# A change to a kernel

A Trainium2 kernel in raw Bass. Each change is traced through the code before it is run; then its result is given, and at the end why.

## The inputs

From the reference program:

~~~python
kernel_name = 'mk_gnn_resnorm_d4_gnn_r64_6934a2'
~~~

The reference program's inputs, by name, type and shape:

~~~text
x: float32 [100000, 64]
src: int32 [50000]
dst: int32 [50000]
edge_weight: float32 [50000]
edge_weight1: float32 [50000, 1]
L0_gnn_W0: float32 [6, 64, 128]
L0_gnn_b0: float32 [128]
L0_gnn_W1: float32 [6, 128, 64]
L0_gnn_b1: float32 [64]
L1_gnn_W_sl: float32 [64, 64]
L1_gnn_b_sl: float32 [64]
L1_gnn_W_sr: float32 [64, 64]
L1_gnn_Wg_l: float32 [64, 256]
L1_gnn_bg_l: float32 [256]
L1_gnn_Wg_r: float32 [64, 256]
L1_gnn_bg_r: float32 [256]
L1_gnn_att: float32 [4, 64]
L1_gnn_b_gat: float32 [64]
L1_gnn_gamma: float32 [64]
L1_gnn_beta: float32 [64]
L2_gnn_W: float32 [64, 64]
L2_gnn_root: float32 [64, 64]
L2_gnn_bias: float32 [64]
L3_gnn_W: float32 [64, 256]
L3_gnn_att_src: float32 [4, 64]
L3_gnn_att_dst: float32 [4, 64]
L3_gnn_bias: float32 [256]
L3_gnn_dense_w: float32 [256, 64]
L3_gnn_dense_b: float32 [64]
~~~

## The kernel

This version passes the check below. Parts that the changes do not touch are left out, as marked.

~~~python
import concourse.bass as bass
from concourse import mybir
from concourse.alu_op_type import AluOpType as ALU
from contextlib import ExitStack
F32 = mybir.dt.float32
I32 = mybir.dt.int32
ACT = mybir.ActivationFunctionType
AX = mybir.AxisListType
N = 100000
E = 50000
D = 64
HID = 128
HOPS = 5
HEADS = 4
P = 128
T = 391
C = T + 1
K8 = 8
NG = C // K8
# ... lines 20 to 24 left out
XL = D + HEADS
RING = 6
# ... lines 27 to 36 left out
        self.handle, self.base = handle, base
    def __call__(self, n):
        return self.handle, self.base + n
class Paced:
    def __init__(self, steps):
        self.steps = steps
        self.number = next(steps, None)
    def to(self, n):
        while self.number is not None and self.number < n:
            self.number = next(self.steps, None)
    def end(self):
        self.to(1 << 30)
class Staggered:
    def __init__(self, chains, apart):
        self.chains, self.apart = [Paced(c) for c in chains], apart
    def to(self, n):
        while True:
            at = [(c.number + i * self.apart, i) for i, c in enumerate(self.chains) if c.number is not None]
            if not at or min(at)[0] >= n:
                return
            c = self.chains[min(at)[1]]
            c.to(c.number + 1)
# ... lines 59 to 68 left out
def bass_gnn_resnorm(nc, x, src, dst, edge_weight, edge_weight1, W0, b0, W1, b1, W_sl, b_sl, W_sr, Wg_l, bg_l,
# ... lines 70 to 73 left out
    def sem(name, total):
        if name not in handles:
            handles[name], counted[name] = nc.alloc_semaphore(name), 0
        s = Sem(handles[name], counted[name])
        counted[name] += total
        return s
    def dram(name, shape, dt=F32):
        return nc.dram_tensor(name, shape, dt, kind="Internal").ap()
    def sb(ctx, name, shape, dt=F32):
        named[name] = named.get(name, 0) + 1
        return ctx.enter_context(nc.sbuf_tensor(f"{name}_{named[name]}", shape, dt))
    x66 = dram("x_with_place", (N * XW // 2, 2))
# ... lines 86 to 91 stand in the diff
    hh, x3 = (dram(n, (CB + RP, XL)) for n in ("h_sage", "x3"))
    srows = dram("head_sums", (RP, W4))
    hs_t = dram("source_features", (RP, D))
    PS = [stack.enter_context(nc.psum_tensor(f"bank{b}", [P, 512], F32)) for b in range(8)]
    ident = sb(stack, "ident", [P, P])
# ... lines 97 to 99 left out
    dsti = sb(stack, "dst_index", [P, C], I32)
# ... lines 101 to 118 left out
    wts = {}
    for n in ("bd_sl", "bd_sr", "bd_gmean", "bd_l2w", "bd_l2root", "bd_l3", "center", "mean"):
        wts[n] = sb(stack, n, [P, P])
# ... lines 122 to 125 left out
        wts[n] = sb(stack, n, shape)
# ... lines 127 to 129 left out
    def weights():
        chain, loaded, spread = sem("chain", 67), sem("weights_loaded", 0), sem("weights_spread", 0)
        with ExitStack() as ctx:
# ... lines 133 to 153 left out
            turned = sb(ctx, "turned", [P, P])
# ... lines 155 to 327 left out
    class Work:
        def __init__(self, ctx, tag, steps, rounds, banks, names, outs, held=None, loads=1, wide=()):
            lanes = len(banks)
            self.steps, self.rounds, self.bank, self.held = steps, rounds, banks, held
            self.mine = [sum(l in self.lanes(r) for r in range(rounds)) for l in range(lanes)]
            self.chain = [sem(f"{tag}_chain{l}", steps * n) for l, n in enumerate(self.mine)]
            self.loaded = [sem(f"{tag}_loaded{l}", 16 * loads * n) for l, n in enumerate(self.mine)]
            self.stored = [[sem(f"{tag}_stored{b}{l}", 16 * k * n) for l, n in enumerate(self.mine)]
                           for b, k in enumerate(outs)]
            self.outs = outs
            self.buf = {n: [sb(ctx, f"{tag}_{n}{l}", [P, 512]) for l in range(lanes)] for n in names}
            self.out = [[sb(ctx, f"{tag}_out{b}{l}", [P, K8 * (XL if b in wide else D)]) for l in range(lanes)]
                        for b in range(len(outs))]
        def lanes(self, r):
            n = len(self.bank)
            return range(n) if self.held is None else range(min(n, self.held - n * r))
        def at(self, r, l, n):
            return self.chain[l](r * self.steps + n)
        def n(self, r, n):
            return r * self.steps + n
        def b(self, name, l):
            return self.buf[name][l][:, :]
# ... lines 350 to 371 left out
    def unturn_sync(e, W, r, n, b, to):
        yield W.n(r, n)
        for l in W.lanes(r):
            e.wait_ge(*W.at(r, l, n))
            table, rows_ = to(l, r)
            e.dma_start(table, W.out[b][l][0:rows_, :]).then_inc(W.stored[b][l].handle, 16)
    def unturn_parts_tensor(e, W, r, n, name, w):
        yield W.n(r, n)
        for l in W.lanes(r):
            e.wait_ge(*W.at(r, l, n))
            for q in range(4):
                two = W.buf[name][l][:, q * P:(q + 1) * P]
# ... lines 384 to 386 left out
    def unturn_parts_vector(e, W, r, n, b, keep=None):
        yield W.n(r, n + 1)
        for l in W.lanes(r):
            e.wait_ge(*W.at(r, l, n + 1))
            e.wait_ge(*W.stored[b][l](16 * r * W.outs[b]))
            to = W.out[b][l][:].rearrange("p (k d) -> p k d", d=XL)
# ... lines 393 to 443 left out
            e.tensor_tensor(W.b(o, l), c, W.b("tmp", l), ALU.mult).then_inc(W.chain[l].handle, 1)
# ... lines 445 to 519 left out
            yield from turn_tensor(e, W, r, U5, piece(W, "xT"))
# ... lines 521 to 554 left out
    ring, of_first, weighted, sums = [], [], [], []
# ... lines 556 to 561 left out
    def columns(tab, g, base=0):
        return tab[base:base + RP, :].rearrange("(p c) d -> p c d", c=C)[:, g * K8:(g + 1) * K8, :]
    def in_slots(n, per):
        return [sum(per(g) for g in range(i, NG, n)) for i in range(n)]
    class Stage:
        def __init__(self, table, top, index, weight, kind, k=0):
# ... lines 568 to 579 left out
        def rows_of(self, g):
            lo = 2 if self.placed else 0
            return ring[g % RING][:, 0:tiles(g), lo:lo + D]
        def ended(self, g):
            return self.fixed(1) if g == NG - 1 else self.summed((g + 1) * K8)
    def gather(e, tab, index, into, top):
        return e.indirect_dma_start(out=into, out_offset=None, in_=tab,
                                    in_offset=bass.IndirectOffsetOnAxis(ap=index, axis=0), bounds_check=top,
                                    oob_is_err=False)
# ... lines 589 to 598 left out
    def stage_tensor(e, st, g, before):
        if g == 0 and before is not None:
            e.wait_ge(*before.fixed(1))
        n = tiles(g) * D
        e.wait_ge(*st.fed(g + 1))
        e.matmul(heads_bank[:, 0:n], ident[:], of_first[g % 2][:].rearrange("p k d -> p (k d)")[:, 0:n],
                 start=g == 0, stop=False).then_inc(st.headed.handle, 1)
    def carry_tensor(e, st, s):
        e.wait_ge(*st.summed(T))
        e.matmul(heads_bank[:, 0:D], link[:], s[:, K8 - 2, :], start=False, stop=True).then_inc(st.carried.handle, 1)
    def feed_vector(e, st, g, wd=None):
# ... lines 610 to 612 left out
        rows_ = st.rows_of(g)
# ... lines 614 to 637 left out
    def fix_vector(e, st, s):
        e.wait_ge(*st.carried(1))
        e.tensor_reduce(s[:, K8 - 1, :], heads_bank[:, :].rearrange("p (k d) -> p d k", d=D), AX.X,
                        ALU.add).then_inc(st.fixed.handle, 1)
    MEAN_LANES = 3
    MEAN_STEPS = {"h": 20, "x3": 15}
# ... lines 644 to 657 left out
    def mean_tensor(e, W, st, kind):
        n = ROWS_OUT[kind]
        for j in range(W.rounds):
            yield from turn_tensor(e, W, j, 0, piece(W, "raw1"), True)
            yield W.n(j, 2)
            e.wait_ge(*st.added(MEAN_LANES * j + W.place + 1))
# ... lines 664 to 666 left out
                yield from unturn_parts_tensor(e, W, j, n, "aT", "lpair")
# ... lines 668 to 671 left out
                yield from unturn_parts_tensor(e, W, j, n, "aT", "g3pair")
# ... lines 673 to 690 left out
    def own_tensor(e, W, r, n):
        for a in range(2):
            half, m = slice(a * D, (a + 1) * D), n + 6 * a
# ... lines 694 to 727 left out
    def own_vector(e, W, r, n):
        for a in range(2):
            yield W.n(r, n + 6 * a + 5)
            for l in W.lanes(r):
                e.wait_ge(*W.at(r, l, n + 6 * a + 5))
                e.tensor_copy(W.keep_own(r, l)[:, a::2, :], W.bank[l][1][:, 0:4 * HEADS].rearrange("p (q h) -> p q h", h=HEADS)
                              ).then_inc(W.chain[l].handle, 1)
    def paced_sums(e, st, g, s, s_before, steps, lo, hi):
        for k in range(tiles(g)):
            sum_vector(e, st, g, k, s, s_before)
            steps.to(lo + (hi - lo) * (k + 1) // K8)
        if g == NG - 1:
            fix_vector(e, st, s)
    def mean_steps(of, lanes):
        return Staggered([of(W) for W in lanes], lanes[0].steps / MEAN_LANES)
    def mean_due(W, slot, part):
        return (slot + part - 1.2) * W.steps / MEAN_LANES
    def means_sync(e, lanes, kind, tab, into):
        steps = mean_steps(lambda W: mean_sync(e, W, kind, into), lanes)
        for g in range(NG):
            mean_load(e, lanes, tab, g)
            steps.to(mean_due(lanes[0], g - 1, 0))
# ... lines 750 to 752 left out
    def means_tensor(e, st, lanes, kind):
        steps = mean_steps(lambda W: mean_tensor(e, W, st, kind), lanes)
        for g in range(NG):
            if g:
                stage_tensor(e, st, g - 1, None)
            steps.to(mean_due(lanes[0], g, 0))
        stage_tensor(e, st, NG - 1, None)
        carry_tensor(e, st, sums[(NG - 1) % 3])
        steps.end()
    def means_vector(e, st, lanes, kind):
        steps = mean_steps(lambda W: mean_vector(e, W, kind), lanes)
        for g in range(NG):
            r, W = g // MEAN_LANES, lanes[g % MEAN_LANES]
# ... lines 766 to 768 left out
            paced_sums(e, st, g, sums[g % 3], sums[(g - 1) % 3], steps, mean_due(W, g, 0), mean_due(W, g, g < NG - 1))
            e.wait_ge(*st.ended(g))
            if r:
                e.wait_ge(*W.at(r - 1, 0, 3))
            e.tensor_tensor(W.buf["raw2"][0][:].rearrange("p (k d) -> p k d", k=K8), sums[g % 3][:],
                            over(rcnt[:, g * K8:(g + 1) * K8], D), ALU.mult).then_inc(st.added.handle, 1)
        steps.end()
    def main():
        with ExitStack() as ctx:
            stage_buffers(ctx)
            wd = sb(ctx, "w_times_dis", [P, C])
# ... lines 780 to 796 stand in the diff
            tails, heads, cf, cb, hr, dn, contn = (small[:, 0:2], small[:, 2:4], small[:, 5:7], small[:, 7:9],
                                                   small[:, 10:11], small[:, 11:12], small[:, 12:13])
# ... lines 799 to 801 left out
            iot = [a.bitcast(I32) for a in scratch[16:18]]
            V = {n: i + 1 for i, n in enumerate(
                "cleared floats masks tests scans links turned ends carry filled sums counts over kept rooted roots "
                "rounded".split())}
            iv = sem("index_vector", len(V))
            it, ia, counted_ = sem("index_tensor", 3), sem("index_scalar", 1), sem("index_counted", 2)
            dst_in, rest_in = sem("dst_loaded", 16 * 3), sem("edges_loaded", 16 * 5)
            dense = [Work(ctx, f"dense{l}", DENSE_STEPS, len(range(l, DB, DENSE_LANES)), [two],
                          ("in", "xT", "yT", "a", "b", "tmp"), (2, 1, 1, 1), wide=(1, 3))
                     for l, two in enumerate(((PS[0], PS[1]), (PS[2], PS[3]), (PS[5], PS[6])))]
            for l, W in enumerate(dense):
                W.place = l
            xc_put = [sem(f"xc_stored{i}", 16 * n) for i, n in enumerate(in_slots(RING, lambda g: 1))]
            xc_got = [sem(f"xc_gathered{i}", 16 * K8 * n) for i, n in enumerate(in_slots(RING, lambda g: 1))]
# ... lines 816 to 820 left out
            hops = [Stage(x66_rows, N - 1, srci, norm, "placed")]
            for k in range(2, HOPS):
# ... lines 823 to 829 stand in the diff
            y_got = [[sem(f"y_loaded{i}", 16 * n) for i, n in enumerate(in_slots(3, lambda g: 1))] for _ in ups]
            xc_in_got = [sem(f"xc_loaded{i}", 16 * n) for i, n in enumerate(in_slots(3, lambda g: 1))]
            x1v, squared, spread_, rooted = sem("x1_vector", 7 * NG), sem("squared", NG), sem("variance", NG), sem("rooted", NG)
            in_order = hops + [top] + ups
            APART = DENSE_STEPS / DENSE_LANES
            EARLY = 20
            SLOTS = (2 + len(hops)) * NG
            LATE = (len(ups) - 1) * NG
            def early(slot):
                return (slot + 1) / SLOTS * (EARLY * DENSE_STEPS + 2 * APART)
# ... lines 840 to 845 left out
            def xc_gpsimd(e):
                e.wait_ge(*dst_in(48))
# ... lines 848 to 856 stand in the diff
                    e.wait_ge(*xs_out[i](16 * len(range(i, DB, 3))))
                for t in range(T):
# ... lines 859 to 885 stand in the diff
            def conv_out(e, g):
                e.wait_ge(*conv["hidden"](2 * g + 2))
                for k in range(K8):
                    y = K8 * g + k
                    if y >= 3:
                        conv_moved_out(e, y - 3)
                    e.matmul(PS[Y_BANKS[y % 3]][:, 0:K6 * D], hid[k % 2][:, (k // 2) * P:(k // 2 + 1) * P],
# ... lines 893 to 912 stand in the diff
            def conv_out_scalar(e, g):
                e.wait_ge(*y_put[g % 2](16 * K6 * (g // 2)))
                for k in range(0, K8, 2):
                    into, of = y_columns(g, k)
                    e.wait_ge(*conv["product"](K8 * g + k + 1))
                    e.copy(into, of).then_inc(conv["out_a"].handle, 1)
            def conv_out_vector(e, g):
                e.wait_ge(*y_put[g % 2](16 * K6 * (g // 2)))
                for k in range(1, K8, 2):
                    into, of = y_columns(g, k)
# ... lines 923 to 934 stand in the diff
                    e.activation(hid[a][:, :], PS[2 + a][:, :], ACT.Identity,
                                 bias=wts["v_b0"][:, 0:1]).then_inc(conv["biased"].handle, 1)
            def conv_leak(e, g):
                for a in range(2):
                    e.wait_ge(*conv["biased"](2 * g + a + 1))
                    e.scalar_tensor_tensor(hid[a][:, :], hid[a][:, :], 0.01, hid[a][:, :], ALU.mult,
                                           ALU.max).then_inc(conv["hidden"].handle, 1)
            def x1_spread(e, g):
                e.wait_ge(*squared(g + 1))
                e.tensor_reduce(mu[g % 2][:], q_buf[g % 2], AX.X, ALU.add).then_inc(spread_.handle, 1)
            def x1_scale(e, g):
                e.wait_ge(*rooted(g + 1))
                e.wait_ge(*ups[-1].stored[g % 3](16 * (g // 3)))
                e.tensor_tensor(o_buf[g % 3], v_buf[g % 2], over(rs[g % 2][:], D), ALU.mult).then_inc(ups[-1].added.handle, 1)
            def x1_rows(e, g):
                v, m, n = v_buf[g % 2], mu[g % 2], 7 * g
                e.wait_ge(*ups[-1].ended(g))
# ... lines 952 to 955 left out
                e.tensor_tensor(v, sums[g % 3][:], y_in[g % 3], ALU.add).then_inc(x1v.handle, 1)
# ... lines 957 to 971 left out
            with nc.Block() as block:
                @block.gpsimd
                def _(e):
                    e.wait_ge(*iv(V["cleared"]))
                    e.iota(iot[0], pattern=[[1, C]], base=0, channel_multiplier=C).then_inc(counted_.handle, 1)
                    e.iota(iot[1], pattern=[[-1, C]], base=T, channel_multiplier=0).then_inc(counted_.handle, 1)
                    xc_gpsimd(e)
                    place_gpsimd(e)
# ... lines 980 to 985 stand in the diff
                                e.wait_ge(*y_put[i](16 * (HOPS + 1) * in_slots(2, lambda g: 1)[i]))
                        elif before is not None:
                            for i in range(3):
                                e.wait_ge(*before.stored[i](16 * in_slots(3, lambda g: 1)[i]))
                        stage_gpsimd(e, st)
                @block.sync
                def _(e):
                    e.wait_ge(*iv(V["cleared"]))
                    whole = lambda a: a[0:FULL * T].rearrange("(p t) -> p t", t=T)
                    rest = lambda a: row(a[FULL * T:E])
                    e.dma_start(dsti[0:FULL, 0:T], whole(dst)).then_inc(dst_in.handle, 16)
                    e.dma_start(dsti[FULL:P, 0:REST], rest(dst)).then_inc(dst_in.handle, 16)
                    e.dma_start(dsti[0:P, T:C], col(dst[0:(P - 1) * T + 1:T])).then_inc(dst_in.handle, 16)
# ... lines 999 to 1018 left out
                    for g in range(NG):
                        for b in (2 * g, 2 * g + 1):
                            if b + 2 < DB:
                                x_in(b + 2)
# ... lines 1023 to 1055 stand in the diff
                        e.wait_ge(*y_put[i](16 * (HOPS + 1) * in_slots(2, lambda g: 1)[i]))
                    steps = late_steps(dense_sync, e)
                    for n, st in enumerate(ups):
                        def y_load(g):
# ... lines 1060 to 1065 left out
                            e.dma_start(y_in[g % 3], columns(ytab[st.k], g)).then_inc(y_got[n][g % 3].handle, 16)
                            if st.k == 0:
                                e.dma_start(xc_in[g % 3], columns(xc, g)).then_inc(xc_in_got[g % 3].handle, 16)
                        y_load(0)
                        y_load(1)
                        for g in range(NG):
                            if g + 2 < NG:
                                y_load(g + 2)
                            if st.k:
                                e.wait_ge(*st.added(g + 1))
                                e.dma_start(columns(utab[st.k], g), o_buf[g % 3]).then_inc(st.stored[g % 3].handle, 16)
                                steps.to(late(n * NG + g - 1))
                            elif g:
                                e.wait_ge(*st.added(g))
                                e.dma_start(columns(x1, g - 1, CB), o_buf[(g - 1) % 3]).then_inc(st.stored[(g - 1) % 3].handle, 16)
                        if st.k == 0:
                            e.wait_ge(*st.added(NG))
                            e.dma_start(columns(x1, NG - 1, CB), o_buf[(NG - 1) % 3]).then_inc(st.stored[(NG - 1) % 3].handle, 16)
# ... lines 1084 to 1087 left out
                    for i in range(3):
                        e.wait_ge(*ups[-1].stored[i](16 * in_slots(3, lambda g: 1)[i]))
                @block.tensor
                def _(e):
                    e.wait_ge(*iv(V["masks"]))
                    e.matmul(PS[5][:, 0:P], ones[:], diag[:], start=True, stop=True).then_inc(it.handle, 1)
                    e.wait_ge(*iv(V["links"]))
                    e.transpose(PS[6][:, 0:P], link[:], ident[:]).then_inc(it.handle, 1)
# ... lines 1096 to 1120 stand in the diff
                    e.wait_ge(*conv["out_v"](4 * NG))
                    steps = late_steps(dense_tensor, e)
                    for n, st in enumerate(ups):
                        for g in range(NG):
                            if g:
                                stage_tensor(e, st, g - 1, ups[n - 1] if n else top)
                            if st.k:
                                steps.to(late(n * NG + g - 0.2))
                        stage_tensor(e, st, NG - 1, None)
                        carry_tensor(e, st, sums[(NG - 1) % 3])
                    steps.end()
                @block.scalar
                def _(e):
                    e.wait_ge(*iv(V["kept"]))
# ... lines 1135 to 1140 stand in the diff
                    conv_out_scalar(e, NG - 1)
                    steps = late_steps(dense_scalar, e)
                    steps.end()
                    for g in range(NG):
                        e.wait_ge(*x1v(7 * g + 7))
                        e.activation(q_buf[g % 2], v_buf[g % 2], ACT.Square).then_inc(squared.handle, 1)
# ... lines 1147 to 1151 left out
                def _(e):
                    e.memset(dsti[:], NO_NODE)
# ... lines 1154 to 1163 left out
                    e.memset(nsame[:], 0.0).then_inc(iv.handle, 1)
# ... lines 1165 to 1170 left out
                    e.tensor_copy(irest, iot[1]).then_inc(iv.handle, 1)
                    e.wait_ge(*iv(V["floats"]))
# ... lines 1173 to 1178 left out
                    e.tensor_scalar(diag[:], ident[:], d[:, 0:1], None, ALU.mult).then_inc(iv.handle, 1)
                    e.wait_ge(*iv(V["masks"]))
# ... lines 1181 to 1183 left out
                    e.tensor_tensor(sc[:, n], first[:, n], irest[:, n], ALU.mult).then_inc(iv.handle, 1)
                    e.wait_ge(*iv(V["tests"]))
# ... lines 1186 to 1191 left out
                    e.tensor_tensor(lf[:, n], l_[:, n], first[:, n], ALU.mult).then_inc(iv.handle, 1)
                    e.wait_ge(*it(1))
                    e.wait_ge(*later(1))
                    e.wait_ge(*iv(V["scans"]))
# ... lines 1196 to 1200 left out
                    e.tensor_copy(heads[:, 1:2], rc[:, 0:1]).then_inc(iv.handle, 1)
                    e.wait_ge(*it(2))
                    e.wait_ge(*iv(V["links"]))
                    e.tensor_copy(linkT[:], PS[6][:, 0:P])
                    e.tensor_tensor(deg[:, n], dw[:, n], rw[:, n], ALU.add)
                    e.tensor_tensor(cnt[:, n], dc[:, n], rc[:, n], ALU.add).then_inc(iv.handle, 1)
                    e.wait_ge(*iv(V["turned"]))
                    e.tensor_tensor(deg[:, n], deg[:, n], w[:, n], ALU.subtract)
                    e.tensor_tensor(cnt[:, n], cnt[:, n], one[:, n], ALU.subtract).then_inc(iv.handle, 1)
                    e.wait_ge(*it(3))
                    e.wait_ge(*iv(V["ends"]))
                    e.tensor_scalar(link_end[:], linkT[:], ends_in[:], None, ALU.mult)
                    e.tensor_copy(small[:, 5:9], PS[7][:, 0:4]).then_inc(iv.handle, 1)
                    e.wait_ge(*iv(V["carry"]))
                    e.scalar_tensor_tensor(deg[:, n], first[:, n], cf[:, 0:1], deg[:, n], ALU.mult, ALU.add)
                    e.scalar_tensor_tensor(cnt[:, n], first[:, n], cf[:, 1:2], cnt[:, n], ALU.mult, ALU.add).then_inc(iv.handle, 1)
                    e.wait_ge(*iv(V["filled"]))
# ... lines 1218 to 1222 left out
                    e.tensor_copy(mlast[:, T:C], ends_in[:]).then_inc(iv.handle, 1)
                    e.wait_ge(*iv(V["sums"]))
# ... lines 1225 to 1228 left out
                    e.tensor_copy(d[:, T:C], d[:, 0:1]).then_inc(iv.handle, 1)
                    e.wait_ge(*iv(V["counts"]))
# ... lines 1231 to 1234 left out
                    e.tensor_scalar(rr, d, float(-ABSENT), None, ALU.add).then_inc(iv.handle, 1)
                    e.wait_ge(*iv(V["over"]))
# ... lines 1237 to 1239 left out
                    e.tensor_tensor(rr, rr, mlast[:], ALU.mult).then_inc(iv.handle, 1)
                    e.wait_ge(*ia(1))
                    e.reciprocal(r_[:, n], r_[:, n])
                    e.wait_ge(*iv(V["kept"]))
                    e.tensor_scalar(headrow[:], hr, float(GONE), None, ALU.add)
                    e.tensor_scalar(scat[:], rr, float(ABSENT), None, ALU.add).then_inc(iv.handle, 1)
                    e.wait_ge(*iv(V["rooted"]))
                    e.tensor_tensor(r_[:, n], r_[:, n], dw[:, n], ALU.mult).then_inc(iv.handle, 1)
                    e.wait_ge(*iv(V["roots"]))
                    e.tensor_tensor(wd[:, n], w[:, n], r_[:, n], ALU.mult)
                    e.tensor_copy(own[:, n, 1], r_[:, n])
                    e.tensor_copy(own[:, n, 0].bitcast(I32), ipt[:, n]).then_inc(iv.handle, 1)
                    steps = early_steps(dense_vector, e)
                    for g in range(2 * NG):
                        steps.to(early(g))
                    for n, st in enumerate(hops):
                        for g in range(NG):
# ... lines 1257 to 1262 stand in the diff
                            e.tensor_copy(dw[:, 0:T], srci[:, 0:T]).then_inc(combined.handle, 1)
                            e.wait_ge(*combined(1))
                            e.tensor_scalar(dc[:, 0:T], d[:, 0:T], float(ABSENT), None, ALU.is_lt)
# ... lines 1266 to 1270 left out
                            e.tensor_tensor(comb[:, 0:T], rw[:, 0:T], dw[:, 0:T], ALU.add).then_inc(combined.handle, 1)
                    steps.end()
# ... lines 1273 to 1285 stand in the diff
                    steps = late_steps(dense_vector, e)
                    for n, st in enumerate(ups):
                        for g in range(NG):
# ... lines 1289 to 1296 left out
                            if st.k:
                                paced_sums(e, st, g, sums[g % 3], sums[(g - 1) % 3], steps, late(slot - 1), late(slot))
                                e.wait_ge(*st.ended(g))
                                e.wait_ge(*y_got[n][g % 3](16 * (g // 3 + 1)))
                                e.wait_ge(*st.stored[g % 3](16 * (g // 3)))
                                e.tensor_tensor(o_buf[g % 3], sums[g % 3][:], y_in[g % 3], ALU.add).then_inc(st.added.handle, 1)
                                continue
                            paced_sums(e, st, g, sums[g % 3], sums[(g - 1) % 3], none, 0, 0)
# ... lines 1305 to 1311 left out
    def mean_stage(kind, tab, into, parts, own_part=None):
        with ExitStack() as ctx:
# ... lines 1314 to 1320 stand in the diff
                def keep(r, _, l=l):
                    at = (MEAN_LANES * r + l) * K8
                    return parts[:, at:at + K8, :]
                def keep_own(r, _, l=l):
                    at = (MEAN_LANES * r + l) * K8
                    return own_part[:, at:at + K8, :]
                W.keep, W.keep_own = keep, keep_own
            with nc.Block() as block:
# ... lines 1329 to 1332 left out
                def _(e):
                    means_sync(e, lanes, kind, tab, into)
                @block.tensor
                def _(e):
                    means_tensor(e, st, lanes, kind)
# ... lines 1338 to 1376 left out
    def logits2(parts, own_part, lg):
# ... lines 1378 to 1381 left out
        put = [sem(f"features_stored{i}", 16 * n) for i, n in enumerate(in_slots(RING, lambda g: 1))]
        node_in = [sem(f"node_loaded{i}", 16 * n) for i, n in enumerate(in_slots(2, lambda g: 1))]
# ... lines 1384 to 1396 left out
            lanes = [{n: sb(ctx, f"quad_{n}{l}", [P, 512]) for n in ("turned", "z0", "z1", "lin")} for l in range(2)]
# ... lines 1398 to 1541 left out
    def logits3(parts, lg):
# ... lines 1543 to 1546 left out
        with ExitStack() as ctx:
            rows_ = [sb(ctx, f"source_row{i}", [P, K8, XL]) for i in range(RING)]
# ... lines 1549 to 1588 left out
    def softmax_terms(lg, tiny):
        V = {n: i + 1 for i, n in enumerate(
# ... lines 1591 to 1690 left out
    def attend(tab, v2, lg):
        LANES = 3
        HD = 14
        LAST = HD + (17 if v2 else 6)
        STEPS = LAST + 2
        APART = STEPS / LANES
        stack_w = wts["gl_stack" if v2 else "g3_stack"]
        banks = ((PS[0], PS[1]), (PS[2], PS[3]), (PS[5], PS[6]))
        got = [sem(f"features_loaded{i}", 16 * n) for i, n in enumerate(in_slots(LANES, lambda g: 1))]
        mine_in = [sem(f"own_loaded{i}", 16 * n) for i, n in enumerate(in_slots(LANES, lambda g: 1))] if v2 else None
        rated, summed, owned, ended = sem("rated", NG), sem("attend_summed", T - 1), sem("owned", NG), sem("heads_ended", NG)
        kept = [sem(f"sums_stored{i}", 16 * n) for i, n in enumerate(in_slots(LANES, lambda g: 1))]
        cleared, found_head, carried, fixed = (sem("attend_cleared", 1), sem("first_head", 16), sem("attend_carried", 1),
# ... lines 1704 to 1710 stand in the diff
            mine = [sb(ctx, f"own_rows{i}", [P, K8, D])[:] for i in range(LANES)] if v2 else raw
            S = [sb(ctx, f"head_sums{i}", [P, K8, W4]) for i in range(LANES)]
            O = [sb(ctx, f"heads{i}", [P, K8, W4]) for i in range(5)]
# ... lines 1714 to 1724 left out
            def rows_tensor(e, l):
                W = lanes[l]
                for j in range(W.rounds):
                    g = LANES * j + l
                    yield from turn_tensor(e, W, j, 0, piece(W, "raw1"), True)
                    yield W.n(j, 2)
                    e.wait_ge(*ended(g + 1))
                    for i in range(4):
                        q, c = i // 2, i % 2
                        def part(l_, n):
                            lo = n * 2 * W4 + q * W4 + c * P
# ... lines 1736 to 1747 left out
                    yield from turn_tensor(e, W, j, LAST, piece(W, "aT"))
            def rows_scalar(e, l):
                W = lanes[l]
                for j in range(W.rounds):
# ... lines 1752 to 1761 left out
                    if v2:
                        e.wait_ge(*W.stored[0][0](16 * j))
                    else:
                        e.wait_ge(*put[l](16 * K8 * j))
                    e.copy(W.out[0][0][:, :], W.bank[0][0][:, :]).then_inc(W.chain[0].handle, 1)
# ... lines 1767 to 1936 left out
~~~

## The check

Each version is built for the chip and then run in the instruction-level simulator with its race detector on. The run must end, and the outputs must be finite and agree with the reference within bounds. A version can fail by a data race, a semaphore race, a deadlock, NaN or inf, wrong values, a read of memory that it has not written, or a refusal by the build. The simulator fills memory that was never written with NaN and refuses most reads of bytes that still belong to an earlier tile. The race detector takes semaphore waits and drains, with what follows from them, as order. Queue order serves between TensorE's matmuls and transposes, except in the row-tile case below; on another engine it does not order a compute instruction's write after an earlier compute instruction's read, whatever the distance. It also counts as data races, when nothing orders them, two engines on one PSUM bank and 32-partition quadrant, reads included; two matmuls from different row tiles of one tiling mode into one bank and quadrant; and two Pool instructions in which different Q7 cores both read or both write the same 16 partitions, the cores being counted from each operand's start partition. A wait on an engine's compute instruction covers its earlier compute instructions. Most reads of SBUF or PSUM bytes last written under another tensor's name are refused, padding included.

## Change 1, to the kernel above

~~~diff
--- before.py
+++ after.py
@@ -86,6 +86,7 @@
     x66_rows = x66.rearrange("(n a) b -> n (a b)", a=XW // 2)
     xc = dram("xc", (RP, D))
     hop = [xc] + [dram(f"hop{k}", (RP, D)) for k in range(1, HOPS)]
+    ttab = [dram(f"turned{k}", (NG * P, 512)) for k in range(HOPS)]
     ytab = [dram(f"y{k}", (RP, D)) for k in range(HOPS + 1)]
     utab = [None] + [dram(f"u{k}", (RP, D)) for k in range(1, HOPS)] + [ytab[HOPS]]
     x1, x2 = (dram(n, (CB + RP, D)) for n in ("x1", "x2"))
@@ -780,17 +781,17 @@
             w = sb(ctx, "w", [P, C])
             own = sb(ctx, "own_place", [P, C, 2])
             xs = [sb(ctx, f"x_placed{i}", [P, K8, XW]) for i in range(3)]
-            cat = [sb(ctx, f"cat{i}", [P, HOPS + 1, K8, D]) for i in range(2)]
-            turned_t = [sb(ctx, f"conv_in{i}", [P, 512]) for i in range(3)]
+            cat = [sb(ctx, f"cat{i}", [P, HOPS, 512]) for i in range(2)]
+            turned_t = [sb(ctx, f"rows_turned{i}", [P, 512]) for i in range(3)]
             hid = [sb(ctx, f"hidden{i}", [P, 512]) for i in range(2)]
             ybuf = [sb(ctx, f"conv_out{i}", [P, HOPS + 1, K8, D]) for i in range(2)]
             y_in = [ybuf[0][:, i, :, :] for i in range(3)]
             xc_in = [ybuf[0][:, 3 + i, :, :] for i in range(3)]
             o_buf = [ybuf[1][:, i, :, :] for i in range(3)]
             v_buf = [ybuf[1][:, 3 + i, :, :] for i in range(2)]
-            q_buf = [cat[0][:, i, :, :] for i in range(2)]
-            scratch = [c[:].rearrange("p m k d -> p (m k d)")[:, i * C:(i + 1) * C] for c in (cat[0], cat[1], ybuf[0], ybuf[1])
-                       for i in range(7)]
+            q_buf = [cat[0][:, i, :].rearrange("p (k d) -> p k d", d=D) for i in range(2)]
+            scratch = [c[:].rearrange("p m n -> p (m n)")[:, i * C:(i + 1) * C] for c in cat for i in range(6)]
+            scratch += [c[:].rearrange("p m k d -> p (m k d)")[:, i * C:(i + 1) * C] for c in ybuf for i in range(7)]
             d, dnext, one, l_, dw, dc, rw, rc, rr, deg, cnt, _, r_, ipt, irest, sc = scratch[0:16]
             lf = flast
             small = sb(ctx, "small", [P, 24])
@@ -823,7 +824,9 @@
                 hops.append(Stage(hop[k - 1], RP - 1, found, norm, "hop"))
             top = Stage(hop[HOPS - 1], RP - 1, found, norm, "top")
             conv = {n: sem("conv_" + n, per * NG) for n, per in
-                    (("turned", 6), ("moved", 6), ("mult", 6), ("biased", 2), ("hidden", 2), ("product", 8), ("out_a", 4), ("out_v", 4))}
+                    (("turned", 1), ("moved", 1), ("mult", 6), ("biased", 2), ("hidden", 2), ("product", 8), ("out_a", 4), ("out_v", 4))}
+            rows_turned, rows_moved = sem("rows_turned", HOPS * NG), sem("rows_moved", HOPS * NG)
+            rows_kept = [sem(f"rows_kept{i}", 16 * len(range(i, HOPS * NG, 3))) for i in range(3)]
             cat_in = [sem(f"cat_loaded{i}", 16 * HOPS * n) for i, n in enumerate(in_slots(2, lambda g: 1))]
             y_put = [sem(f"y_stored{i}", 16 * (HOPS + 1) * n) for i, n in enumerate(in_slots(2, lambda g: 1))]
             ups = [Stage(utab[k + 1], RP - 1, found, norm, "up", k) for k in range(HOPS - 1, -1, -1)]
@@ -848,9 +851,11 @@
                 for g in range(NG):
                     i = g % RING
                     e.wait_ge(*xc_put[i](16 * (g // RING)))
+                    if g >= RING:
+                        e.wait_ge(*rows_turned(g - RING + 1))
                     for k in range(K8):
                         t = g * K8 + k
-                        gather(e, x, dsti[:, t:t + 1], ring[i][:, k, 0:D], N - 1).then_inc(xc_got[i].handle, 16)
+                        gather(e, x, dsti[:, t:t + 1], flat(ring[i])[:, k * D:(k + 1) * D], N - 1).then_inc(xc_got[i].handle, 16)
             def place_gpsimd(e):
                 e.wait_ge(*iv(V["rounded"]))
                 for i in range(3):
@@ -859,27 +864,49 @@
                     e.indirect_dma_start(out=x66, out_offset=bass.IndirectOffsetOnAxis(ap=place_at[:, t:t + 1], axis=0),
                                          in_=own[:, t, :], in_offset=None, bounds_check=N * XW // 2 - 1,
                                          oob_is_err=False).then_inc(placed.handle, 16)
+            def flat(a):
+                return a[:].rearrange("p k d -> p (k d)")[:, 0:K8 * D]
+            def rows_turn(e, n, g, rows_):
+                e.wait_ge(*rows_moved(n * NG + g))
+                for q in range(4):
+                    m = e.transpose(PS[7][:, q * P:(q + 1) * P], rows_[:, q * P:(q + 1) * P], ident[:])
+                m.then_inc(rows_turned.handle, 1)
+            def xc_turn(e, g):
+                e.wait_ge(*xc_got[g % RING](16 * K8 * (g // RING + 1)))
+                rows_turn(e, 0, g, flat(ring[g % RING]))
+            def hop_turn(e, st, n, g):
+                e.wait_ge(*st.ended(g))
+                rows_turn(e, n, g, sums[g % 3][:].rearrange("p k d -> p (k d)"))
+            def rows_move(e, n, g):
+                u = n * NG + g
+                e.wait_ge(*rows_turned(u + 1))
+                e.wait_ge(*rows_kept[u % 3](16 * (u // 3)))
+                e.copy(turned_t[u % 3][:, :], PS[7][:, :]).then_inc(rows_moved.handle, 1)
+            def rows_keep(e, n, g):
+                u = n * NG + g
+                e.wait_ge(*rows_moved(u + 1))
+                e.dma_start(ttab[n][g * P:(g + 1) * P, :], turned_t[u % 3][:, :]).then_inc(rows_kept[u % 3].handle, 16)
             K6 = HOPS + 1
             Y_BANKS = (5, 6, 7)
-            def conv_turn(e, g, m):
-                n = K6 * g + m
+            def conv_turn(e, g):
+                e.wait_ge(*top.ended(g))
+                if g >= 2:
+                    e.wait_ge(*conv["moved"](g - 1))
+                two = sums[g % 3][:].rearrange("p k d -> p (k d)")
+                for q in range(4):
+                    t = e.transpose(PS[g % 2][:, q * P:(q + 1) * P], two[:, q * P:(q + 1) * P], ident[:])
+                t.then_inc(conv["turned"].handle, 1)
+            def conv_mult(e, g, m):
                 if m == 0:
                     e.wait_ge(*cat_in[g % 2](16 * HOPS * (g // 2 + 1)))
-                    e.wait_ge(*top.ended(g))
-                if n >= 2:
-                    e.wait_ge(*conv["moved"](n - 1))
-                two = cat[g % 2][:, m, :, :].rearrange("p k d -> p (k d)")
-                for q in range(4):
-                    t = e.transpose(PS[n % 2][:, q * P:(q + 1) * P], two[:, q * P:(q + 1) * P], ident[:])
-                t.then_inc(conv["turned"].handle, 1)
-            def conv_mult(e, g, m):
-                n = K6 * g + m
-                e.wait_ge(*conv["moved"](n + 1))
-                if m == 0 and g:
-                    e.wait_ge(*conv["biased"](2 * g))
+                    if g:
+                        e.wait_ge(*conv["biased"](2 * g))
+                if m == HOPS:
+                    e.wait_ge(*conv["moved"](g + 1))
+                rhs = turned_t[g % 3][:, :] if m == HOPS else cat[g % 2][:, m, :]
                 for a in range(2):
                     half = slice(a * D, (a + 1) * D)
-                    t = e.matmul(PS[2 + a][:, :], wts["w0pair"][half, m, :], turned_t[n % 3][half, :], start=m == 0, stop=m == HOPS)
+                    t = e.matmul(PS[2 + a][:, :], wts["w0pair"][half, m, :], rhs[half, :], start=m == 0, stop=m == HOPS)
                 t.then_inc(conv["mult"].handle, 1)
             def conv_moved_out(e, y):
                 e.wait_ge(*conv["out_v" if y % 2 else "out_a"](y // 2 + 1))
@@ -893,20 +920,18 @@
                              wts["w1cat"][:].rearrange("p k m -> p (k m)"), start=True,
                              stop=True).then_inc(conv["product"].handle, 1)
             def conv_tensor(e, g):
-                conv_turn(e, g, 0)
-                conv_turn(e, g, 1)
+                conv_turn(e, g)
+                for m in range(HOPS + 1):
+                    conv_mult(e, g, m)
                 if g:
                     conv_out(e, g - 1)
-                for m in range(K6):
-                    conv_mult(e, g, m)
-                    if m + 2 < K6:
-                        conv_turn(e, g, m + 2)
-            def conv_move(e, g, m):
-                n = K6 * g + m
-                e.wait_ge(*conv["turned"](n + 1))
-                if n >= 3:
-                    e.wait_ge(*conv["mult"](n - 2))
-                e.copy(turned_t[n % 3][:, :], PS[n % 2][:, :]).then_inc(conv["moved"].handle, 1)
+            def conv_move(e, g):
+                e.wait_ge(*conv["turned"](g + 1))
+                if g < 3:
+                    e.wait_ge(*rows_kept[g](16 * len(range(g, HOPS * NG, 3))))
+                else:
+                    e.wait_ge(*conv["mult"](K6 * (g - 2)))
+                e.copy(turned_t[g % 3][:, :], PS[g % 2][:, :]).then_inc(conv["moved"].handle, 1)
             def y_columns(g, k):
                 y = K8 * g + k
                 return (ybuf[g % 2][:, :, k, :], PS[Y_BANKS[y % 3]][:, 0:K6 * D].rearrange("p (k d) -> p k d", d=D))
@@ -923,12 +948,9 @@
                     e.wait_ge(*conv["product"](K8 * g + k + 1))
                     e.tensor_copy(into, of).then_inc(conv["out_v"].handle, 1)
             def conv_scalar(e, g):
-                conv_move(e, g, 0)
-                conv_move(e, g, 1)
+                conv_move(e, g)
                 if g:
                     conv_out_scalar(e, g - 1)
-                for m in range(2, K6):
-                    conv_move(e, g, m)
                 e.wait_ge(*conv["mult"](K6 * (g + 1)))
                 e.wait_ge(*conv["product"](K8 * g))
                 for a in range(2):
@@ -980,6 +1002,7 @@
                     e.wait_ge(*placed(16 * T))
                     for i in range(RING):
                         e.wait_ge(*xc_put[i](16 * in_slots(RING, lambda g: 1)[i]))
+                    e.wait_ge(*rows_turned(NG))
                     for st, before in zip(in_order, [None] + in_order):
                         if st is ups[0]:
                             for i in range(2):
@@ -1023,33 +1046,41 @@
                             x_out(b)
                         i = g % RING
                         e.wait_ge(*xc_got[i](16 * K8 * (g // RING + 1)))
-                        e.dma_start(columns(xc, g), ring[i][:, :, 0:D]).then_inc(xc_put[i].handle, 16)
+                        e.dma_start(columns(xc, g), flat(ring[i]).rearrange("p (k d) -> p k d", d=D)).then_inc(xc_put[i].handle, 16)
+                        if g:
+                            rows_keep(e, 0, g - 1)
                         steps.to(early(g - 1))
+                    rows_keep(e, 0, NG - 1)
                     for g in range(NG):
                         steps.to(early(NG + g - 1))
                     for n, st in enumerate(hops):
                         for g in range(NG):
                             e.wait_ge(*st.ended(g))
                             e.dma_start(columns(hop[n + 1], g), sums[g % 3][:]).then_inc(st.stored[g % 3].handle, 16)
+                            if g >= 2:
+                                rows_keep(e, n + 1, g - 2)
                             steps.to(early((2 + n) * NG + g - 1))
+                        rows_keep(e, n + 1, NG - 2)
+                        rows_keep(e, n + 1, NG - 1)
                     steps.end()
                     def cat_load(g):
                         if g >= 2:
-                            e.wait_ge(*conv["turned"](6 * (g - 1)))
+                            e.wait_ge(*conv["mult"](K6 * (g - 1)))
                         for m in range(HOPS):
-                            e.dma_start(cat[g % 2][:, m, :, :], columns(hop[m], g)).then_inc(cat_in[g % 2].handle, 16)
+                            e.dma_start(cat[g % 2][:, m, :], ttab[m][g * P:(g + 1) * P, :]).then_inc(cat_in[g % 2].handle, 16)
                     def y_store(g):
                         e.wait_ge(*conv["out_a"](4 * (g + 1)))
                         e.wait_ge(*conv["out_v"](4 * (g + 1)))
                         for k in range(HOPS + 1):
                             e.dma_start(columns(ytab[k], g), ybuf[g % 2][:, k, :, :]).then_inc(y_put[g % 2].handle, 16)
                     for i in range(3):
-                        e.wait_ge(*hops[-1].stored[i](16 * in_slots(3, lambda g: 1)[i]))
+                        e.wait_ge(*rows_kept[i](16 * len(range(i, HOPS * NG, 3))))
                     cat_load(0)
                     for g in range(1, NG):
                         cat_load(g)
-                        if g >= 2:
-                            y_store(g - 2)
+                        if g >= 3:
+                            y_store(g - 3)
+                    y_store(NG - 3)
                     y_store(NG - 2)
                     y_store(NG - 1)
                     for i in range(2):
@@ -1096,25 +1127,34 @@
                     e.wait_ge(*iv(V["ends"]))
                     e.matmul(PS[7][:, 0:2], link[:], tails, start=True, stop=True)
                     e.matmul(PS[7][:, 2:4], linkT[:], heads, start=True, stop=True).then_inc(it.handle, 1)
+                    e.wait_ge(*iv(V["carry"]))
                     steps = early_steps(dense_tensor, e)
                     for g in range(2 * NG):
+                        if 1 <= g <= NG:
+                            xc_turn(e, g - 1)
                         steps.to(early(g))
                     for n, st in enumerate(hops):
                         for g in range(NG):
                             if g:
                                 stage_tensor(e, st, g - 1, hops[n - 1] if n else None)
+                            if g >= 2:
+                                hop_turn(e, st, n + 1, g - 2)
                             steps.to(early((2 + n) * NG + g - 0.2))
                         stage_tensor(e, st, NG - 1, None)
+                        hop_turn(e, st, n + 1, NG - 2)
                         carry_tensor(e, st, sums[(NG - 1) % 3])
+                        hop_turn(e, st, n + 1, NG - 1)
                     steps.end()
                     for W in dense:
                         e.wait_ge(*W.at(EARLY - 1, 0, DENSE_STEPS))
+                    e.wait_ge(*rows_moved(HOPS * NG))
                     for g in range(1, NG):
                         stage_tensor(e, top, g - 1, hops[-1])
-                        if g == NG - 1:
-                            stage_tensor(e, top, g, None)
-                            carry_tensor(e, top, cat[g % 2][:, HOPS, :, :])
-                        conv_tensor(e, g - 1)
+                        if g >= 2:
+                            conv_tensor(e, g - 2)
+                    stage_tensor(e, top, NG - 1, None)
+                    conv_tensor(e, NG - 2)
+                    carry_tensor(e, top, sums[(NG - 1) % 3])
                     conv_tensor(e, NG - 1)
                     conv_out(e, NG - 1)
                     e.wait_ge(*conv["out_a"](4 * NG))
@@ -1135,6 +1175,17 @@
                     e.activation(r_[:, 0:T], r_[:, 0:T], ACT.Sqrt).then_inc(ia.handle, 1)
                     e.preload_act_table_set("natural_log_exp_and_others")
                     steps = early_steps(dense_scalar, e)
+                    for g in range(2 * NG):
+                        if 1 <= g <= NG:
+                            rows_move(e, 0, g - 1)
+                        steps.to(early(g))
+                    for n in range(1, HOPS):
+                        for g in range(NG):
+                            if g >= 2:
+                                rows_move(e, n, g - 2)
+                            steps.to(early((1 + n) * NG + g))
+                        rows_move(e, n, NG - 2)
+                        rows_move(e, n, NG - 1)
                     steps.end()
                     for g in range(NG):
                         conv_scalar(e, g)
@@ -1257,6 +1308,7 @@
                             slot = (2 + n) * NG + g
                             feed_vector(e, st, g, wd)
                             e.wait_ge(*st.stored[g % 3](16 * (g // 3)))
+                            e.wait_ge(*rows_turned((n + 1) * NG + max(0, g - 2)))
                             paced_sums(e, st, g, sums[g % 3], sums[(g - 1) % 3], steps, early(slot - 1), early(slot))
                         if n == 0:
                             e.tensor_copy(d[:, 0:T], found[:, 0:T])
@@ -1273,13 +1325,18 @@
                     none = Paced(iter(()))
                     for g in range(NG):
                         feed_vector(e, top, g)
+                        if g >= 3:
+                            e.wait_ge(*conv["turned"](g - 2))
+                        else:
+                            e.wait_ge(*rows_turned(HOPS * NG))
+                            e.wait_ge(*hops[-1].stored[g](16 * in_slots(3, lambda g: 1)[g]))
+                        paced_sums(e, top, g, sums[g % 3], sums[(g - 1) % 3], none, 0, 0)
+                        if g >= 3:
+                            conv_out_vector(e, g - 3)
                         if g >= 2:
-                            e.wait_ge(*conv["turned"](6 * (g - 1)))
-                        paced_sums(e, top, g, cat[g % 2][:, HOPS, :, :], cat[(g - 1) % 2][:, HOPS, :, :], none, 0, 0)
-                        if g >= 2:
-                            conv_out_vector(e, g - 2)
-                        if g:
-                            conv_leak(e, g - 1)
+                            conv_leak(e, g - 2)
+                    conv_out_vector(e, NG - 3)
+                    conv_leak(e, NG - 2)
                     conv_out_vector(e, NG - 2)
                     conv_leak(e, NG - 1)
                     conv_out_vector(e, NG - 1)
@@ -1314,7 +1371,7 @@
             stage_buffers(ctx)
             st = Stage(tab, CB + RP - 1, comb, None, "mean")
             names = ("raw1", "raw2", "xT", "aT") + (("z0", "z1", "lin") if kind == "h" else ("a", "tmp"))
-            lanes = [Work(ctx, f"rows{l}", MEAN_STEPS[kind], len(range(l, NG, MEAN_LANES)), [two], names, (1,), wide=(0,))
+            lanes = [Work(ctx, f"lane{l}", MEAN_STEPS[kind], len(range(l, NG, MEAN_LANES)), [two], names, (1,), wide=(0,))
                      for l, two in enumerate(((PS[0], PS[1]), (PS[2], PS[3]), (PS[5], PS[6])))]
             for l, W in enumerate(lanes):
                 W.place = l
@@ -1704,7 +1761,7 @@
                                                sem("attend_fixed", 1))
         put = [sem(f"attend_put{l}", 16 * K8 * n) for l, n in enumerate(in_slots(LANES, lambda g: 1))] if not v2 else None
         with ExitStack() as ctx:
-            lanes = [Work(ctx, f"attend{l}", STEPS, n, [banks[l]], ("raw1", "xT", "aT", "a", "b", "tmp", "gt0", "gt1"),
+            lanes = [Work(ctx, f"lane{l}", STEPS, n, [banks[l]], ("raw1", "xT", "aT", "a", "b", "tmp", "gt0", "gt1"),
                           (1 if v2 else 0,)) for l, n in enumerate(in_slots(LANES, lambda g: 1))]
             hs = [sb(ctx, f"features{i}", [P, K8, D]) for i in range(LANES)]
             raw = [W.buf["raw1"][0][:].rearrange("p (k d) -> p k d", k=K8) for W in lanes]
~~~

### Trace

1. The diff, in order.
- DRAM `ttab` (5 tables of 49*128 x 512).
- `cat` becomes [P, 5, 512]; `rows_turned{i}` buffers; `q_buf` and `scratch` re-cut.
- Semaphores: `turned`/`moved` now 1 per group; new `rows_turned`, `rows_moved` (245 each) and `rows_kept`.
- The xc gather lands in `flat(ring[i])` and waits on `rows_turned`.
- New helpers turn through PS[7], copy on ScalarE and store by sync.
- `conv_turn`, `conv_mult`, `conv_tensor`, `conv_move` and `conv_scalar` are reordered.
- gpsimd waits `rows_turned(NG)`.
- sync stores and reloads turned rows; `y_store` lags by 3.
- tensor turns xc and hops, then runs the top stage with the conv two groups behind and the carry moved.
- scalar moves rows among the early steps.
- vector waits for turns before reusing `sums`, and its conv work is delayed.
- Two Work tags are renamed.

2. Scratch. `cat` has 2560 columns against 6*392 = 2352, and `ybuf` 3072 against 7*392 = 2744. That gives 12 + 14 = 26 pieces; the printed uses reach index 17. Uses on the left-out lines are unknown. The printed slices fit.

3. Ring reuse. Does the gather for g=6 overwrite rows still being turned? It waits `rows_turned(1)`, the turn of group 0, and `xc_put[0](16)`. At g=48 the wait is `rows_turned(43)`, covering group 42, same slot. Hop gathers wait `rows_turned(49)` and every `xc_put`. Both readers are covered.

4. PS[7]. The first turn follows `iv(V["carry"])`, which covers the VectorE copy out of PS[7]. Turn u waits `rows_moved(u)`, so turn 100 starts after copy 99. Conv use of PS[7] as a Y bank follows `rows_moved(245)`. No bank conflict shows. Each transpose writes 128 fp32 columns, four filling the 2 KiB bank.

5. `sums` reuse in the hops. At g=3 of hop n vector waits `rows_turned((n+1)*49+1)`, group 0 turned. At g=48 it waits for 46, covering group 45. At g=0 the wait covers the whole previous stage. Tensor turns g-2 on iteration g, and vector at iteration g needs only g-3, turned on tensor's iteration g-1. The counts meet.

6. `rows_kept`. Move u waits 16*(u//3) on slot u%3: u=3 waits 16, u=244 waits 16*81 on slot 1. Sync keeps the rows in u order. Slot lengths are 82, 82, 81. In conv, `conv_move(g<3)` waits for the full totals, so the buffers are free.

7. Interleaving with the dense steps. Could `rows_keep(0, g-1)` on sync starve a dense load that scalar needs? Scalar has then run to `early(g-1)` and sync to `early(g-2)`, a lag of one slot. In the hops the existing `st.ended(g)` wait already tolerates two. The dense_sync lines are left out, so the start-up trip stays unsettled on the printed lines.

8. Conv steady state, g=20. Tensor iteration 20 issues stage 19, then `conv_tensor(18)`: turn 18, six mults, `conv_out(17)`. `conv_out(17)` waits `hidden(36)`, made by `conv_leak(17)` on vector iteration 19. Its product y=8*17+4=140 waits for y=137, odd, so `out_v(69)`; groups 0..16 give 68, so it needs `conv_out_vector(17)`, on vector iteration 20 after `paced_sums` 20. Those sums wait `conv["turned"](18)`, group 17 turned, already done. Vector `feed` 20 needs nothing later than stage 18 or 19. The steady state moves.

9. Conv last trips. NG = 392//8 = 49, so vector's last iteration is g=48. Its printed order is: `feed_vector(e, top, 48)`; wait `conv["turned"](46)`; `paced_sums(...)`; `conv_out_vector(e, 45)`; `conv_leak(e, 46)`. `paced_sums` ends with `if g == NG - 1: fix_vector(e, st, s)`, and `fix_vector` begins with `e.wait_ge(*st.carried(1))`. So `conv_out_vector(45)` and `conv_leak(46)` stand behind the carry.

10. Where does tensor issue the carry? After the loop: `stage_tensor(e, top, NG - 1, None)`, `conv_tensor(e, NG - 2)`, and only then `carry_tensor(e, top, sums[(NG - 1) % 3])`. Does anything before it need vector's work after `fix_vector`? Loop iteration g=48 runs `conv_tensor(46)`, which calls `conv_out(45)`. Its `hidden(92)` comes from `conv_leak(45)` on vector iteration 47, fine. At k=4, y=364 and `conv_moved_out(361)` waits `out_v(361//2+1)` = 181. Vector gives four per group: groups 0..44 give 180. The 181st is the first copy of `conv_out_vector(45)`, on vector iteration 48 behind `fix_vector`.

11. The cycle: tensor stands at `out_v >= 181` inside `conv_out(45)`. Vector stands in iteration 48: its feed may itself proceed, but the sums need `fixed`, so it stops no later than `carried >= 1`. `carry_tensor` comes later on tensor's own in-order queue. Could scalar supply `out_v`? `conv_out_scalar` increments only `out_a`. Even past this point, `conv_out(46)` in `conv_tensor(47)` needs `hidden(94)` from `conv_leak(46)`, also behind the same fix. The removed text issued stage 48 and the carry before `conv_tensor(NG - 2)`; the added text puts that conv group before the carry. The Trainium skill's hang page names an unsatisfiable set of semaphore waits as a hang, which matches.

12. Remaining places. `cat_load(g)` for g>=2 waits `mult(6*(g-1))`, group g-2 consumed, so the load is safe. `cat_load(0)` waits for all `rows_kept`, so the turned tables are written. `y_store(g-3)` after `cat_load(g)` is consistent with the tensor order. Matmul operands in `cat` and `turned_t` share the partition half with `w0pair[half]`. Nothing printed fails earlier.

13. Weighing. The start-up interleave is only possible; the cycle of steps 9 to 11 holds on every schedule, from printed lines and exact counts. The forecast is that tensor stops in `conv_out(45)` and vector in `fix_vector` of the top stage, with no end to the run.

Verdict before the run: it deadlocks (chance of passing: 3 in 100).

### Result

The version deadlocked.

~~~text
DeadlockException: Deadlock detected!
simulate(): machine quiescent with 13 timeline(s) still parked — deadlock:
  Core 0: PE waits for SP, SP waits for ACT, ACT waits for PE.
  Core 0: PE is stuck at I-19312 (EventSemaphore, just before kernel.py:358): dense0_loaded0 (Sem111) is 0 and must be >= 16. SP I-15052 (DMACopy, kernel.py:479) would add 16, but comes 1 instruction after I-15051, where SP is stuck; 32 more instructions would add to it.
  Core 0: SP is stuck at I-15051 (DMACopy, kernel.py:888): rows_moved (Sem175) is 0 and must be >= 1. ACT I-30230 (TensorCopy, kernel.py:884) would add 1, but comes 4 instructions after I-30224, where ACT is stuck; 244 more instructions woul
~~~

## Trying a fix

PE waits for `dense0_loaded0` >= 16, that is, the first dense load. SP would issue it one instruction later but waits in `rows_keep(e, 0, 0)` for `rows_moved` >= 1; ACT, four instructions short of that copy, waits for PE; the last line is cut. On SP, `early(-1)` is 0, so trip 0 issues no load, and trip 1 puts the added `rows_keep` before `steps.to(early(0))`. ACT moves group 0 only after its own `steps.to(early(0))`. The cure here is for SP to issue dense steps through `early(g - 1)` before keeping group g-1; the keep after the loop lags one slot in the same way. Swapping order leaves the pacing alone. Steps 9 to 11 name another cycle, mended too: the top stage's last heads and carry must precede `conv_tensor(e, NG - 3)`.

~~~diff
--- before.py
+++ after.py
@@ -1048,7 +1048,8 @@
                         e.wait_ge(*xc_got[i](16 * K8 * (g // RING + 1)))
                         e.dma_start(columns(xc, g), flat(ring[i]).rearrange("p (k d) -> p k d", d=D)).then_inc(xc_put[i].handle, 16)
+                        steps.to(early(g - 1))
                         if g:
                             rows_keep(e, 0, g - 1)
-                        steps.to(early(g - 1))
+                    steps.to(early(NG - 1))
                     rows_keep(e, 0, NG - 1)
                     for g in range(NG):
@@ -1151,9 +1152,10 @@
                     for g in range(1, NG):
                         stage_tensor(e, top, g - 1, hops[-1])
+                        if g == NG - 1:
+                            stage_tensor(e, top, g, None)
+                            carry_tensor(e, top, sums[g % 3])
                         if g >= 2:
                             conv_tensor(e, g - 2)
-                    stage_tensor(e, top, NG - 1, None)
                     conv_tensor(e, NG - 2)
-                    carry_tensor(e, top, sums[(NG - 1) % 3])
                     conv_tensor(e, NG - 1)
                     conv_out(e, NG - 1)
~~~

SP now issues each load that ACT needs before waiting for its move. The early carry waits only for the sums of group 48, which need `conv["turned"](46)`, issued on tensor's previous trip; `fix_vector` then releases `conv_out_vector(45)`. No count or buffer changes. The remaining risk is the end of each hop: PE paces to 0.2 slot short of ACT, and the dense steps in that gap lie on left-out lines. A pass is likely. Chance of passing: 77 in 100.

The patched version passed the check.

The run confirms that the two hunks together end the deadlock; neither was tested alone, and the patched version was not run on a chip. That the end of each hop holds is shown by the pass alone, since the dense steps in that gap lie on left-out lines. The patch cures the fault, and the change stays whole. Tensor now waits for group 48's sums before `conv_tensor(46)`. "must precede" is too strong: with change 1's tensor order, vector could instead run `fix_vector` later, after `conv_out_vector(46)`. Right after `conv_leak(46)` would be too early, since `conv_out(46)` at y=372 waits for `out_v` 185 and groups 0..45 give 184.

## Why change 1 failed

The rule comes from the code and the message: a wait on an in-order queue deadlocks if what satisfies it depends on work that stands behind it on that queue. Before the change, sync's paced steps had no wait on ScalarE's row copies ahead of them. A chip would hang too, since the Trainium skill's page on debugging hangs names unsatisfiable semaphore waits as a cause.

The trace in hindsight. Right outcome, but by another cause than the one reported. Step 7 asked the deciding question and left it open because `dense_sync` is left out; it did not run g = 1, where sync has gone only to `early(-1)` = 0.

Step 12, "Nothing printed fails earlier", is false: sync parks in its g = 1 trip. Step 13, "tensor stops in `conv_out(45)`", is false: PE parks at the first dense load. Its "vector in `fix_vector` of the top stage" is false too: `rows_moved` is still 0, and vector's first top-stage sums wait for all 245 turns. Its "only possible" for the start-up is false as well, since that cycle is what stopped the run.

In step 11, "the sums need `fixed`" is false: vector makes `fixed` itself, in `fix_vector` after those sums, and the wait there is for `carried`. The cycle of steps 9 to 11 still recounts correctly (`out_v` 181 against 180), but the failing run never reached it. The patched version lacks it, since the carry now comes before `conv_tensor(46)`; no run showed that cycle by itself.

To carry over. When a new wait is put on an in-order queue, or work on it is reordered around a wait, run the first and last trips with the real numbers and check that nothing the wait's producers need stands behind the wait on that queue.
